# A change to a kernel

A Trainium2 kernel in raw Bass. Each change is traced through the code before it is run; then its result is given, and at the end why.

## The inputs

The reference program's inputs, by name, type and shape:

~~~text
x: float32 [16, 112, 256]
ctx_1024: float32 [16, 375, 256]
L0_xattn_Wq: float32 [256, 256]
L0_xattn_bq: float32 [256]
L0_xattn_Wk: float32 [256, 256]
L0_xattn_bk: float32 [256]
L0_xattn_Wv: float32 [256, 256]
L0_xattn_bv: float32 [256]
L0_xattn_Wo: float32 [256, 256]
L0_xattn_bo: float32 [256]
L0_ffn_classifier_weight: float32 [40, 256]
L0_ffn_e_score_correction_bias: float32 [40]
L0_ffn_gate_up_proj: float32 [40, 256, 256]
L0_ffn_down_proj: float32 [32, 256, 128]
L1_xattn_Wq: float32 [256, 256]
L1_xattn_bq: float32 [256]
L1_xattn_Wk: float32 [256, 256]
L1_xattn_bk: float32 [256]
L1_xattn_Wv: float32 [256, 256]
L1_xattn_bv: float32 [256]
L1_xattn_Wp: float32 [256, 256]
L1_xattn_bp: float32 [256]
L1_ffn_w_gate: float32 [704, 256]
L1_ffn_w_up: float32 [704, 256]
L1_ffn_w_down: float32 [256, 704]
~~~

## The kernel

This version passes the check below. Parts that the changes do not touch are left out, as marked.

~~~python
import numpy as np
import concourse.bass as bass
from concourse import mybir
from contextlib import ExitStack
F32 = mybir.dt.float32
F16 = mybir.dt.float16
U32 = mybir.dt.uint32
ALU = mybir.AluOpType
ACT = mybir.ActivationFunctionType
AX_X = mybir.AxisListType.X
B, S, D = 16, 112, 256
M = 375
KC = 125
NJ = M // KC
H, HD = 16, 16
C2 = D // 128
PAIRS = H // 2
GT, GI = 4, 4
ER, EZ, TOPK, EI = 32, 8, 6, 128
ET = ER + EZ
ESCALE = 2.5
CH = 4
CB = B // CH
CT = CB * S
FI = 704
FCH = [128] * 5 + [64]
NR = 4
ORDER = "R RC RC S RC Rv RC Rv RC RC Ra RvC Ra RvC Ra RCa Ra T aCM aCaCa vv O aaa".replace(" ", "")
EPS = 1e-5
PRED = 1.0 - 2.0 ** -22
MAGIC = 1.5 * 2.0 ** 22
class Chain:
    def __init__(self, eng, sem):
        self.eng, self.sem, self.base, self.i, self.per, self.k = eng, sem, 0, None, 0, 0
    def enter(self, i, per):
        self.i, self.per, self.k = i, per, 0
    def leave(self, trips):
        assert self.k == self.per, f"{self.k} links in a pass, not {self.per}"
        self.base += trips * self.per
        self.i, self.k = None, 0
    def link(self, ins):
        ins.then_inc(self.sem, 1)
        self.k += 1
        if self.i is None:
            self.base += 1
            self.k = 0
            self.eng.wait_ge(self.sem, self.base)
        else:
            self.eng.wait_ge(self.sem, self.i * self.per + (self.base + self.k))
class Tally:
    def __init__(self, eng, name):
        self.eng, self.reg = eng, eng.alloc_register(name)
        eng.reg_mov(self.reg, 0)
    def now(self):
        return self.eng.snap(self.reg, min_val=0, max_val=ER * CH)
    def step(self, n=1):
        self.eng.reg_add(self.reg, self.reg, n)
def build(nc, x, ctxT, attn, wc, ebias, powers, wgu, wdn, fg, fu, fd, out):
    ctx = ExitStack()
    with ctx:
        def sb(name, shape, dt=F32):
            return ctx.enter_context(nc.sbuf_tensor(name, shape, dt))
        def sem(name):
            return ctx.enter_context(nc.semaphore(name))
        kscr = nc.dram_tensor("kscr", (B, 2, D, M), F16, kind="Internal").ap()
        qscr = nc.dram_tensor("qscr", (B, 2, D, S), F16, kind="Internal").ap()
        X = sb("X", [S, B * D])
        ident = sb("ident", [128, 128])
        ident16 = sb("ident16", [128, 128], F16)
        wq = [sb(f"wq{l}", [128, C2, D]) for l in (0, 1)]
        wk = [sb(f"wk{l}", [128, C2, D]) for l in (0, 1)]
        wv = [sb(f"wv{l}", [128, C2, D]) for l in (0, 1)]
        wo = [sb(f"wo{l}", [128, C2, D]) for l in (0, 1)]
        bqk = [sb(f"bqk{l}", [128, 2 * C2]) for l in (0, 1)]
# ... lines 75 to 77 left out
        ctx_sb = [sb(f"ctx{p}", [128, C2, M]) for p in (0, 1)]
# ... lines 79 to 82 left out
        xn = [sb(f"xn{p}", [128, D]) for p in (0, 1)]
        xT = [sb(f"xT{p}", [128, C2, S]) for p in (0, 1)]
        ksp = [sb(f"ksp{p}", [128, 2, C2, M], F16) for p in (0, 1)]
        qsp = [sb(f"qsp{p}", [128, 2, C2, S], F16) for p in (0, 1)]
        Kp = sb("Kp", [128, NR * PAIRS * M], F16)
        Qz = sb("Qz", [128, NR * PAIRS * 2 * S], F16)
        Vx = [sb(f"Vx{p}", [128, NJ, H, 32]) for p in (0, 1)]
# ... lines 90 to 100 left out
        W = sb("W", [128, B * ET])
# ... lines 102 to 110 left out
        masks = sb("masks", [1, 2 * CH], U32)
        wraw = sb("wraw", [128, 6 * D])
        fgT = sb("fgT", [128, C2, FI])
        fuT = sb("fuT", [128, C2, FI])
# ... lines 115 to 120 left out
              for p in (0, 1)]
        probs, biased, gt, eq, cu, c2 = (spare[0:S, B * ET * n:B * ET * (n + 1)].rearrange("q (b e) -> q b e", e=ET)
                                         for n in range(6))
        spare1 = Pr[1][:, :, :, :].rearrange("r j h q -> r (j h q)")
        sg, hf, qh = (spare1[:, FI * n:FI * (n + 1)] for n in range(3))
        xq = spare1[:, 3 * FI:3 * FI + D]
        xqT = spare1[:, 3 * FI + D:3 * FI + D + C2 * S].rearrange("p (c q) -> p c q", c=C2)
        hT = spare1[:, 3 * FI + D + C2 * S:3 * FI + D + (C2 + 6) * S].rearrange("p (c q) -> p c q", c=6)
        qr, qc, wqu = (spare[:, 6 * D * n:6 * D * (n + 1)] for n in range(3))
        ps = ctx.enter_context(nc.psum_tensor("ps", [128, 8, 512], F32))
        psf = ps[:, :, :].rearrange("p k n -> p (k n)")
        LG0, LGW = 2 * 512, 64
        s_w = sem("s_w")
        s_id = sem("s_id")
        s_ms = sem("s_ms")
        s_dch = sem("s_dch")
        s_mv = sem("s_mv")
        s_moe = sem("s_moe")
        s_ctx = [sem(f"s_ctx{p}") for p in (0, 1)]
        s_xn, s_tx, s_xT = sem("s_xn"), sem("s_tx"), sem("s_xT")
        s_km, s_qm = sem("s_km"), sem("s_qm")
        s_kh, s_kl, s_qh, s_ql = sem("s_kh"), sem("s_kl"), sem("s_qh"), sem("s_ql")
        s_kst = [sem(f"s_kst{p}") for p in (0, 1)]
        s_kq = [sem(f"s_kq{p}") for p in (0, 1)]
        s_vc = [sem(f"s_vc{p}") for p in (0, 1)]
# ... lines 146 to 153 left out
        s_gw = [sem(f"s_gw{p}") for p in (0, 1)]
        s_dw = [sem(f"s_dw{p}") for p in (0, 1)]
        s_us, s_uc, s_mk = sem("s_us"), sem("s_uc"), sem("s_mk")
        s_gu, s_si, s_he, s_yd, s_ya = (sem(n) for n in ("s_gu", "s_si", "s_he", "s_yd", "s_ya"))
        s_fw = sem("s_fw")
        s_fq, s_ft, s_fe = sem("s_fq"), sem("s_ft"), sem("s_fe")
        s_zm = sem("s_zm")
        s_zx, s_zt, s_zT = sem("s_zx"), sem("s_zt"), sem("s_zT")
        s_zg, s_zs, s_zh, s_zht, s_zhT, s_zd, s_zy = (sem(n) for n in (
            "s_zg", "s_zs", "s_zh", "s_zht", "s_zhT", "s_zd", "s_zy"))
        s_out = sem("s_out")
        block = ctx.enter_context(nc.Block())
        NW = 16 * (2 * 7 + 1 + 3)
        def kslot(s):
            return (0, 0, 1)[s]
        def qslot(s):
            return (0, 1, 0)[s]
        def load_masks(eng):
            eng.wait_ge(s_mk, 1)
            return [[eng.value_load(masks[0:1, 2 * c + p:2 * c + p + 1], min_val=0, max_val=2 ** (ER // 2) - 1)
                     for p in (0, 1)] for c in range(CH)]
        @block.sync
        def _(sp):
            scratch = sp.alloc_register("sp_scratch")
            for par in (0, 1):
                sp.sem_inc(s_kst[par], 16)
            sp.dma_start(X[:, :].rearrange("q (b d) -> q b d", b=B), x.rearrange("b q d -> q b d")).then_inc(s_w, 16)
            for l in (0, 1):
                a = attn[l]
                for dst, src in ((wq[l], a["wq"]), (wk[l], a["wk"]), (wv[l], a["wv"]), (wo[l], a["wo"])):
                    sp.dma_start(dst[:, :, :], src.rearrange("(c p) o -> p c o", p=128)).then_inc(s_w, 16)
                sp.dma_start(bqk[l][:, :], a["bqk"]).then_inc(s_w, 16)
                sp.dma_start(bv_sb[l][:, :], a["bv"]).then_inc(s_w, 16)
                sp.dma_start(bo_sb[l][:, :], a["bo"]).then_inc(s_w, 16)
            sp.dma_start(wc_sb[:, :, :], wc.rearrange("(c p) o -> p c o", p=128)).then_inc(s_w, 16)
            sp.dma_start(eb_sb[:, :], ebias.partition_broadcast(128)).then_inc(s_w, 16)
            sp.dma_start(pow_sb[:, :], powers).then_inc(s_w, 16)
            for l in (0, 1):
                def load_ctx(b, par):
                    sp.dma_start(ctx_sb[par][:, :, :],
                                 ctxT[bass.ds(b, 1)].rearrange("b (c p) m -> p (b c) m", p=128)).then_inc(s_ctx[par], 16)
                def store_split(b, n, par):
                    for s_part in (s_kh, s_kl, s_qh, s_ql):
                        sp.wait_ge(s_part, n)
                    sp.dma_start(kscr[bass.ds(b, 1)].rearrange("b s (c p) m -> p (b s c) m", p=128),
                                 ksp[par][:, :, :, :].rearrange("p s c m -> p (s c) m")).then_inc(s_kst[par], 16)
                    sp.dma_start(qscr[bass.ds(b, 1)].rearrange("b s (c p) m -> p (b s c) m", p=128),
                                 qsp[par][:, :, :, :].rearrange("p s c m -> p (s c) m")).then_inc(s_kst[par], 16)
                if l == 1:
                    sp.wait_ge(s_moe, 1)
                for par in (0, 1):
                    load_ctx(par, par)
                with sp.Fori(0, B // 2 - 1) as i:
                    for par in (0, 1):
                        n = i * 2 + (B * l + par + 2)
                        sp.wait_ge(s_km, n)
                        load_ctx(i * 2 + (par + 2), par)
                        store_split(i * 2 + par, n, par)
                for par in (0, 1):
                    store_split(B - 2 + par, B * l + B + par, par)
                for par in (0, 1):
                    sp.wait_ge(s_kst[par], 32 * (B // 2) * (l + 1) + 16)
                def load_values_ctx(b, par):
                    sp.dma_start(ctx_sb[par][:, :, :],
                                 ctxT[bass.ds(b, 1)].rearrange("b (c p) m -> p (b c) m", p=128)).then_inc(s_vc[par], 16)
                def work_out(v):
                    if not isinstance(v, int):
                        sp.reg_mov(scratch, v)
                def place(b, n):
                    v = (b & NR - 1) * n
                    work_out(v)
                    return v
                def load_kq(b, par, at):
                    for s in range(3):
                        kd = kscr[bass.ds(b, 1), kslot(s)].rearrange("b (p r) m -> r (b p) m", r=32)
                        sp.dma_start(Kp[32 * s:32 * s + 32, bass.ds(at[0], PAIRS * M)].rearrange(
                            "r (p m) -> r p m", p=PAIRS), kd).then_inc(s_kq[par], 16)
                        for a in (0, 1):
                            qd = qscr[bass.ds(b, 1), qslot(s)].rearrange("b (p a r) m -> a r (b p) m", a=2, r=HD)[a]
                            r0 = 32 * s + HD * a
                            sp.dma_start(Qz[r0:r0 + HD, bass.ds(at[1], PAIRS * 2 * S)].rearrange(
                                "r (p a q) -> r p a q", p=PAIRS, a=2)[:, :, a, :], qd).then_inc(s_kq[par], 16)
                sp.wait_ge(s_mv, 5)
                def places(b):
                    return place(b, PAIRS * M), place(b, PAIRS * 2 * S)
                def flatten(g, at):
                    sp.wait_ge(s_mT, g + 1)
                    for part in (0, 1):
                        sp.dma_start(Qz[96 + part:97 + part, bass.ds(at, PAIRS * 2 * S)].rearrange("o (h q) -> o h q", q=S),
                                     mT[H * part:H * part + H, :]).then_inc(s_fl, 16)
                half = B // 2 * l
# ... lines 245 to 269 left out
                if l == 0:
                    def load_gate_up(e, par):
                        sp.dma_start(wgu_sb[par][:, :, :], wgu[bass.ds(e, 1)].rearrange(
                            "e (c p) o -> p (e c) o", p=128)).then_inc(s_gw[par], 16)
                    def load_down(e, par):
                        sp.dma_start(wdn_sb[par][:, :], wdn[bass.ds(e, 1)].rearrange(
                            "e p o -> p (e o)")).then_inc(s_dw[par], 16)
# ... lines 277 to 281 left out
                    def chunks_of(i, par):
                        return sum((bits[c][par] >> i & 1 for c in range(1, CH)), bits[0][par] >> i & 1)
                    def refill_gate_up(i, par):
                        past_up.step(chunks_of(i, par))
                        sp.wait_ge(s_he, past_up.now() + 2)
                        load_gate_up(i * 2 + (par + 2), par)
                    def refill_down(i, par):
                        past_down.step(chunks_of(i, par))
                        sp.wait_ge(s_ya, past_down.now() + 2)
                        load_down(i * 2 + (par + 2), par)
                    refill_gate_up(0, 0)
                    with sp.Fori(0, ER // 2 - 2) as i:
                        refill_gate_up(i, 1)
                        refill_down(i, 0)
# ... lines 296 to 300 left out
            for n, w in enumerate((fg, fu)):
                if n >= 1:
                    sp.wait_ge(s_fq, n)
                sp.dma_start(wraw[:, 0:5 * D].rearrange("p (t d) -> p t d", d=D),
                             w[0:640, :].rearrange("(t p) d -> p t d", p=128)).then_inc(s_fw, 16)
                sp.dma_start(wraw[0:64, 5 * D:6 * D], w[640:704, :]).then_inc(s_fw, 16)
            sp.wait_ge(s_fq, 2)
            sp.dma_start(wraw[:, 0:2 * FI].rearrange("p (t d) -> p t d", d=FI),
                         fd.rearrange("(t p) d -> p t d", p=128)).then_inc(s_fw, 16)
            with sp.Fori(0, B) as i:
                sp.wait_ge(s_zy, i + 1)
                sp.dma_start(out[bass.ds(i, 1)].rearrange("b q d -> q (b d)"), X[:, bass.ds(i * D, D)]).then_inc(s_out, 16)
            sp.wait_ge(s_out, 16 * B)
        @block.gpsimd
        def _(pool):
            nc.gpsimd.memset(ones[:, :], 1.0).then_inc(s_ms, 1)
            nc.gpsimd.memset(onecol[:, :], 1.0).then_inc(s_ms, 1)
            nc.gpsimd.memset(ident[:, :], 0.0).then_inc(s_id, 1)
            nc.gpsimd.memset(ident16[:, :], 0.0).then_inc(s_id, 1)
            pool.wait_ge(s_id, 2)
            for m in (ident, ident16):
                nc.gpsimd.affine_select(out=m[:, :], in_=m[:, :], compare_op=ALU.not_equal, fill=1.0, base=0,
                                        pattern=[[-1, 128]], channel_multiplier=1).then_inc(s_id, 1)
        @block.tensor
        def _(pe):
            mm = nc.tensor.matmul
            pe.wait_ge(s_w, NW)
            pe.wait_ge(s_id, 4)
            pe.wait_ge(s_ms, 2)
            pe.wait_ge(s_mv, 5)
            pe.sem_inc(s_km, 1)
            for start in (s_tx, s_kh, s_kl, s_qh, s_ql, s_oq, s_y):
                pe.sem_inc(start, 1)
            pe.sem_inc(s_av, 2)
            pe.sem_inc(s_mx, 2)
            pe.sem_inc(s_ex, 2)
            for l in (0, 1):
                g0 = B * l
                if l == 1:
                    pe.wait_ge(s_moe, 1)
                with pe.Fori(0, B // 2) as i:
                    for par in (0, 1):
                        n = i * 2 + (g0 + par + 1)
                        pe.wait_ge(s_xn, n)
                        for c in range(C2):
                            last = nc.tensor.transpose(ps[:, 6 + par, c * S:(c + 1) * S],
                                                       xn[par][0:S, 128 * c:128 * c + 128], ident[0:S, 0:S])
                        last.then_inc(s_tx, 1)
                        pe.wait_ge(s_ctx[par], i * 16 + 16 * (B // 2 * l + 1))
                        pe.wait_ge(s_kl, i * 2 + (g0 + par + 1))
                        for m in range(C2):
                            for c in range(C2):
                                last = mm(ps[:, 2 * par + m, 0:M], wk[l][:, c, 128 * m:128 * m + 128],
                                          ctx_sb[par][:, c, :], start=(c == 0), stop=(c == C2 - 1))
                        last.then_inc(s_km, 1)
                        pe.wait_ge(s_xT, n)
                        for m in range(C2):
                            for c in range(C2):
                                last = mm(ps[:, 4 + par, m * S:(m + 1) * S], wq[l][:, c, 128 * m:128 * m + 128],
                                          xT[par][:, c, :], start=(c == 0), stop=(c == C2 - 1))
                        last.then_inc(s_qm, 1)
                pe.wait_ge(s_ql, g0 + B + 1)
                pe.wait_ge(s_kl, g0 + B + 1)
                pe.wait_ge(s_kh, g0 + B + 1)
                pe.wait_ge(s_qh, g0 + B + 1)
                def kp(g):
                    return (g & NR - 1) * (PAIRS * M)
                def qz(g):
                    return (g & NR - 1) * (PAIRS * 2 * S)
                def score_rows(g, par, h):
                    pe.wait_ge(s_mx, g * H + (h + 1))
                    last = mm(ps[0:S, h % 2, 0:M], Qz[0:96, bass.ds(qz(g) + h * S, S)],
                              Kp[0:96, bass.ds(kp(g) + h // 2 * M, M)],
                              start=True, stop=True)
                    last.then_inc(s_sq, 1)
                def score_cols(g, par, t, j):
                    k = NJ * t + j
                    pe.wait_ge(s_ex, g * (NJ * GT) + (k + 1))
                    for u in (0, 1):
                        p = 2 * t + u
                        last = mm(ps[0:KC, 2 + k % 2, u * 2 * S:(u + 1) * 2 * S],
                                  Kp[0:98, bass.ds(kp(g) + (p * M + j * KC), KC)],
                                  Qz[0:98, bass.ds(qz(g) + 2 * p * S, 2 * S)], start=True, stop=True)
                    last.then_inc(s_st, 1)
                def sum_values(g, par, t, j):
                    if j == 0:
                        pe.wait_ge(s_ex, g * (NJ * GT) + (NJ * (t + 1) + 2))
                    if t == 0 and j == 0:
                        pe.wait_ge(s_ve, g * 2 + 2)
                        pe.wait_ge(s_oq, g + 1)
# ... lines 391 to 396 left out
                def turn_sums(g):
                    pe.wait_ge(s_oe, g + 1)
                    for t in range(GT):
                        last = nc.tensor.transpose(ps[0:S, 4, 128 * t:128 * t + 128], Ot[:, t, :], ident[:, :])
                    last.then_inc(s_to, 1)
                def turn_values(g):
                    pe.wait_ge(s_oq, g + 2)
                    pe.wait_ge(s_y, g + 1)
                    for c in range(C2):
                        last = nc.tensor.transpose(ps[:, 7, D + S * c:D + S * (c + 1)], Oq[0:S, 128 * c:128 * c + 128],
                                                   ident[0:S, 0:S])
                    last.then_inc(s_tn, 1)
                def turn_maxima(g):
                    pe.wait_ge(s_mm, g + 1)
                    nc.tensor.transpose(ps[0:2 * H, 6, 256:256 + S // 2].bitcast(F16), mm16[0:S, :],
                                        ident16[0:S, 0:S]).then_inc(s_mt, 1)
# ... lines 413 to 424 left out
                def project_out(g):
                    pe.wait_ge(s_on, g + 1)
                    mm(ps[0:S, 7, 0:D], ones[0:1, 0:S], bo_sb[l][0:1, :], start=True, stop=False)
                    for c in range(C2):
                        last = mm(ps[0:S, 7, 0:D], On[:, c, :], wo[l][:, c, :], start=False, stop=(c == C2 - 1))
                    last.then_inc(s_ym, 1)
# ... lines 431 to 469 left out
                if l == 0:
                    for start in (s_rt, s_rT2, s_lg):
                        pe.sem_inc(start, 2)
                    def router_turn(b, par):
                        pe.wait_ge(s_rxn, b + 1)
                        pe.wait_ge(s_rT2, b + 1)
                        for c in range(C2):
                            last = nc.tensor.transpose(ps[:, par, c * S:(c + 1) * S],
                                                       xn[par][0:S, 128 * c:128 * c + 128], ident[0:S, 0:S])
                        last.then_inc(s_rt, 1)
                    def logits(b, par):
                        pe.wait_ge(s_rxT, b + 1)
                        for c in range(C2):
                            last = mm(psf[0:S, bass.ds(b * LGW + LG0, ET)], xT[par][:, c, :], wc_sb[:, c, :],
                                      start=(c == 0), stop=(c == C2 - 1))
                        last.then_inc(s_lg, 1)
# ... lines 486 to 494 left out
                    pe.wait_ge(s_rT2, B + 2)
                    mm(ps[0:1, 4, 0:CH * ER], onecol[0:S, :], used[0:S, :], start=True, stop=True).then_inc(s_uc, 1)
                    for start in (s_he, s_ya):
                        pe.sem_inc(start, 2)
# ... lines 499 to 535 left out
            for w, dst in ((0, fgT), (1, fuT), (2, fdT)):
                pe.wait_ge(s_fq, w + 1)
                for a in range(6 if w < 2 else 2):
                    for c in range(C2 if w < 2 else 6):
# ... lines 540 to 543 left out
                        else:
                            src, r, n = wqu[:, a * FI + 128 * c:a * FI + 128 * c + FCH[c]], FCH[c], 128
                        nc.tensor.transpose(ps[0:r, k % 2, 0:n], src, ident[0:n, 0:n]).then_inc(s_ft, 1)
                        k += 1
            pe.wait_ge(s_fe, k)
            def gate_up(i):
# ... lines 550 to 555 left out
                for w, bank in ((fgT, 0), (fuT, 2)):
                    for half_ in (0, 1):
                        for c in range(C2):
                            last = mm(ps[0:S, bank + half_, 0:FI // 2], xqT[:, c, :],
                                      w[:, c, half_ * (FI // 2):(half_ + 1) * (FI // 2)],
                                      start=(c == 0), stop=(c == C2 - 1))
                last.then_inc(s_zg, 1)
            def ffn_down(i):
                pe.wait_ge(s_zh, i + 1)
                for c in range(6):
                    last = nc.tensor.transpose(ps[0:FCH[c], 5 + c // 3, (c % 3) * S:(c % 3 + 1) * S],
                                               qh[0:S, 128 * c:128 * c + FCH[c]], ident[0:S, 0:S])
                last.then_inc(s_zht, 1)
                pe.wait_ge(s_zhT, i * 3 + 3)
                for c in range(6):
                    last = mm(ps[0:S, 7, 0:D], hT[0:FCH[c], c, :], fdT[0:FCH[c], c, :], start=(c == 0), stop=(c == 5))
                last.then_inc(s_zd, 1)
            gate_up(0)
            with pe.Fori(0, B - 1) as i:
                gate_up(i + 1)
                ffn_down(i)
            ffn_down(B - 1)
        @block.scalar
        def _(act):
            A = nc.scalar.activation
            for l in (0, 1):
                g0 = B * l
                if l == 0:
                    act.wait_ge(s_w, NW)
                else:
                    act.wait_ge(s_moe, 1)
                with act.Fori(0, B // 2) as i:
                    for par in (0, 1):
                        n = i * 2 + (g0 + par + 1)
                        act.wait_ge(s_tx, n + 1)
                        A(xT[par][:, :, :].rearrange("p c q -> p (c q)"), ps[:, 6 + par, 0:C2 * S], ACT.Copy).then_inc(s_xT, 1)
                        act.wait_ge(s_km, n + 1)
                        act.wait_ge(s_kst[par], i * 32 + (32 * (B // 2 * l) + 16))
                        for m in range(C2):
                            last = A(ksp[par][:, 0, m, :], ps[:, 2 * par + m, 0:M], ACT.Identity, bias=bqk[l][:, 2 + m:3 + m])
                        last.then_inc(s_kh, 1)
                        act.wait_ge(s_qm, n)
                        for m in range(C2):
                            last = A(qsp[par][:, 0, m, :], ps[:, 4 + par, m * S:(m + 1) * S], ACT.Identity,
                                     bias=bqk[l][:, m:m + 1])
                        last.then_inc(s_qh, 1)
                scale = 0.25 if l == 0 else -0.25
                def exps(g, par, t):
                    for j in range(NJ):
                        k = NJ * t + j
                        act.wait_ge(s_st, g * (NJ * GT) + (k + 1))
                        A(Pr[par][0:KC, j, GI * t:GI * t + GI, :].rearrange("r h q -> r (h q)"),
                          ps[0:KC, 2 + k % 2, 0:GI * S], ACT.Exp, scale=scale).then_inc(s_ex, 1)
                def values_out(g, par):
                    act.wait_ge(s_vm, g + 1)
                    A(Vx[par][0:KC, 0:2, :, 0:HD],
                      ps[0:KC, 5, :].rearrange("r (j h d) -> r j h d", j=2, d=HD), ACT.Copy).then_inc(s_ve, 1)
                    A(Vx[par][0:KC, 2, :, 0:HD], ps[0:KC, 6, 0:D].rearrange("r (h d) -> r h d", d=HD),
                      ACT.Copy).then_inc(s_ve, 1)
                def values_turned(g):
                    act.wait_ge(s_tn, g + 1)
                    for c in range(C2):
                        last = A(On[:, c, :], ps[:, 7, D + S * c:D + S * (c + 1)], ACT.Identity, bias=bv_sb[l][:, c:c + 1])
                    last.then_inc(s_on, 1)
                def batch(g, par, prev, more):
                    act.wait_ge(s_av, g + 1)
                    for t in range(GT):
                        exps(g, par, t)
                        if prev and t == GT - 2:
                            values_turned(g - 1)
                    act.wait_ge(s_av, g + 3)
                    A(Ot[:, :, :].rearrange("r t q -> r (t q)"), ps[:, 4, 0:GT * S], ACT.Copy).then_inc(s_oe, 1)
                    if more:
                        values_out(g + 1, 1 - par)
# ... lines 630 to 636 left out
                if l == 0:
                    with act.Fori(0, B // 2) as i:
                        for par in (0, 1):
                            n = i * 2 + (par + 1)
                            act.wait_ge(s_rt, n + 2)
                            act.wait_ge(s_lg, n)
                            A(xT[par][:, :, :].rearrange("p c q -> p (c q)"), ps[:, par, 0:C2 * S], ACT.Copy).then_inc(s_rxT, 1)
                            for c in range(C2):
                                last = A(xT2[:, c, bass.ds((i * 2 + par) * S, S)], ps[:, par, c * S:(c + 1) * S], ACT.Copy)
                            last.then_inc(s_rT2, 1)
                    act.wait_ge(s_lx, 1)
                    A(probs, probs, ACT.Exp).then_inc(s_xe, 1)
                    bits = load_masks(act)
                    silus_done = Tally(act, "act_silus")
                    with act.Fori(0, ER // 2) as i:
                        for par in (0, 1):
                            for c in range(CH):
                                with act.If(bits[c][par] >> i & 1):
                                    n = silus_done.now()
                                    act.wait_ge(s_gu, n + 1)
                                    A(hE[par][c], ps[:, bass.ds(n & 1, 1), 0:CT].rearrange("p o q -> p (o q)"),
                                      ACT.Silu).then_inc(s_si, 1)
                                    silus_done.step()
            k = 0
            for w, dst in ((0, fgT), (1, fuT), (2, fdT)):
                for a in range(6 if w < 2 else 2):
                    for c in range(C2 if w < 2 else 6):
                        act.wait_ge(s_ft, k + 1)
                        if w < 2:
                            o, r, n = dst[:, c, 128 * a:128 * a + FCH[a]], 128, FCH[a]
                        else:
                            o, r, n = dst[0:FCH[c], c, 128 * a:128 * a + 128], FCH[c], 128
                        A(o, ps[0:r, k % 2, 0:n], ACT.Copy).then_inc(s_fe, 1)
                        k += 1
            def gate(i):
                act.wait_ge(s_zt, i + 1)
                A(xqT[:, :, :].rearrange("p c q -> p (c q)"), ps[:, 4, 0:C2 * S], ACT.Copy).then_inc(s_zT, 1)
                act.wait_ge(s_zg, i + 1)
                A(sg[0:S, :].rearrange("p (a b) -> p a b", a=2), ps[0:S, 0:2, 0:FI // 2], ACT.Silu).then_inc(s_zs, 1)
            def turned(i):
                act.wait_ge(s_zht, i + 1)
                A(hT[:, 0:3, :].rearrange("p c q -> p (c q)"), ps[:, 5, 0:3 * S], ACT.Copy).then_inc(s_zhT, 1)
                A(hT[:, 3:5, :].rearrange("p c q -> p (c q)"), ps[:, 6, 0:2 * S], ACT.Copy).then_inc(s_zhT, 1)
                A(hT[0:64, 5, :], ps[0:64, 6, 2 * S:3 * S], ACT.Copy).then_inc(s_zhT, 1)
            gate(0)
            with act.Fori(0, B - 1) as i:
# ... lines 683 to 686 left out
        def _(dve):
            V = nc.vector
            ch = Chain(dve, s_dch)
            def hold():
                V.memset(junk[:, :], 0.0)
            def norms():
                for b in range(B):
                    last = V.bn_stats(stats[0:S, 6 * b:6 * b + 6], X[:, b * D:(b + 1) * D])
                ch.link(last)
                for b in range(B):
                    last = V.bn_aggr(mv[0:S, 2 * b:2 * b + 2], stats[0:S, 6 * b:6 * b + 6])
                ch.link(last)
                mva = mv[0:S, :].rearrange("p (b e) -> p b e", e=2)
                ch.link(V.tensor_scalar(var[0:S, :], mva[:, :, 1], EPS, None, ALU.add))
                ch.link(V.tensor_scalar(nt[0:S, :].bitcast(U32), var[0:S, :].bitcast(U32), 1, None, ALU.logical_shift_right))
                ch.link(V.tensor_scalar(rstd[0:S, :].bitcast(U32), nt[0:S, :].bitcast(U32), -1.0, float(0x5F3759DF),
                                        ALU.mult, ALU.add))
                for _ in range(4):
                    ch.link(V.tensor_tensor(nt[0:S, :], rstd[0:S, :], rstd[0:S, :], ALU.mult))
                    ch.link(V.tensor_tensor(nt[0:S, :], nt[0:S, :], var[0:S, :], ALU.mult))
                    ch.link(V.tensor_scalar(nt[0:S, :], nt[0:S, :], -0.5, 1.5, ALU.mult, ALU.add))
                    ch.link(V.tensor_tensor(rstd[0:S, :], rstd[0:S, :], nt[0:S, :], ALU.mult))
            def layer_norm(b, dst):
                return V.tensor_scalar(dst[0:S, :], X[:, bass.ds(b * D, D)], mv[0:S, bass.ds(b * 2, 1)],
                                       rstd[0:S, bass.ds(b, 1)], ALU.subtract, ALU.mult)
            def quantise(p, src, dst, nb):
                n = 16 * nb
                blk = lambda t: t[0:p, 0:n].rearrange("p (b e) -> p b e", e=16)
                scb = sc6[0:p, 0:nb].rearrange("p (b o) -> p b o", o=1).broadcast_to([p, nb, 16])
                rcb = rc6[0:p, 0:nb].rearrange("p (b o) -> p b o", o=1).broadcast_to([p, nb, 16])
                ch.link(V.tensor_reduce(amax[0:p, 0:nb], blk(src), AX_X, ALU.max, apply_absolute_value=True))
                ch.link(V.tensor_scalar(sc6[0:p, 0:nb], amax[0:p, 0:nb], 1.0 / 6.0, 1e-12, ALU.mult, ALU.max))
                ch.link(V.reciprocal(rc6[0:p, 0:nb], sc6[0:p, 0:nb]))
                ch.link(V.tensor_tensor(blk(qr), blk(src), rcb, ALU.mult))
                ch.link(V.tensor_scalar(qc[0:p, 0:n].bitcast(U32), qr[0:p, 0:n].bitcast(U32), 0x7F800000, None,
                                        ALU.bitwise_and))
                ch.link(V.tensor_scalar(qc[0:p, 0:n], qc[0:p, 0:n], 1.0, MAGIC, ALU.max, ALU.mult))
                ch.link(V.scalar_tensor_tensor(qr[0:p, 0:n], qr[0:p, 0:n], PRED, qc[0:p, 0:n], ALU.mult, ALU.add))
                ch.link(V.tensor_tensor(qr[0:p, 0:n], qr[0:p, 0:n], qc[0:p, 0:n], ALU.subtract))
                return V.tensor_tensor(blk(dst), blk(qr), scb, ALU.mult)
            for p in (0, 1):
                V.memset(Vx[p][:, :, :, :], 1.0).then_inc(s_mv, 1)
            V.memset(Qz[:, :], 0.0).then_inc(s_mv, 1)
            V.memset(Kp[96:128, :], 1.0).then_inc(s_mv, 1)
            V.memset(wraw[64:128, 5 * D:6 * D], 0.0).then_inc(s_mv, 1)
            dve.wait_ge(s_mv, 5)
            dve.wait_ge(s_w, NW)
            for l in (0, 1):
                g0 = B * l
                norms()
                def split_low(n, par):
                    dve.wait_ge(s_kh, n + 1)
                    for m in range(C2):
                        last = V.scalar_tensor_tensor(ksp[par][:, 1, m, :], ps[:, 2 * par + m, 0:M],
                                                      bqk[l][:, 2 + m:3 + m], ksp[par][:, 0, m, :], ALU.add, ALU.subtract)
                    last.then_inc(s_kl, 1)
                    dve.wait_ge(s_qh, n + 1)
                    for m in range(C2):
                        last = V.scalar_tensor_tensor(qsp[par][:, 1, m, :], ps[:, 4 + par, m * S:(m + 1) * S],
                                                      bqk[l][:, m:m + 1], qsp[par][:, 0, m, :], ALU.add, ALU.subtract)
                    last.then_inc(s_ql, 1)
                layer_norm(0, xn[0]).then_inc(s_xn, 1)
                with dve.Fori(0, B // 2 - 1) as i:
                    for par in (0, 1):
                        n = i * 2 + (g0 + par + 1)
                        dve.wait_ge(s_tx, n)
                        layer_norm(i * 2 + (par + 1), xn[1 - par]).then_inc(s_xn, 1)
                        split_low(n, par)
                dve.wait_ge(s_tx, g0 + B - 1)
                layer_norm(B - 1, xn[1]).then_inc(s_xn, 1)
                split_low(g0 + B - 1, 0)
                split_low(g0 + B, 1)
                red = ALU.max if l == 0 else ALU.min
                def maxima(g, h0, h1):
                    for h in range(h0, h1):
                        dve.wait_ge(s_sq, g * H + (h + 1))
                        V.tensor_reduce(ext[0:S, h:h + 1], ps[0:S, h % 2, 0:M], AX_X, red).then_inc(s_mx, 1)
                def maxima_out(g):
                    dve.wait_ge(s_mx, g * H + (H + 2))
                    ch.link(V.tensor_scalar(mm16[0:S, 0:H], ext[0:S, :], -1.0, None, ALU.mult))
                    V.scalar_tensor_tensor(mm16[0:S, H:2 * H], ext[0:S, :], -1.0, mm16[0:S, 0:H],
                                           ALU.mult, ALU.subtract).then_inc(s_mm, 1)
                    dve.wait_ge(s_mt, g + 1)
                    if not (isinstance(g, int) and g == 0):
                        dve.wait_ge(s_fl, g * 32)
                    V.tensor_copy(mT[0:2 * H, :], ps[0:2 * H, 6, 256:256 + S // 2].bitcast(F16)).then_inc(s_mT, 1)
                def normalise(g):
                    dve.wait_ge(s_to, g + 1)
                    sums = ps[0:S, 4, :].rearrange("q (h e) -> q h e", e=32)
                    ch.link(V.reciprocal(den[0:S, :], sums[:, :, HD]))
                    V.tensor_tensor(Oq[0:S, :].rearrange("q (h d) -> q h d", d=HD), sums[:, :, 0:HD],
                                    den[0:S, :].rearrange("q (h o) -> q h o", o=1).broadcast_to([S, H, HD]),
                                    ALU.mult).then_inc(s_oq, 1)
                def residual(g, b):
                    dve.wait_ge(s_ym, g + 1)
                    xb = X[:, bass.ds(b * D, D)]
                    V.tensor_tensor(xb, xb, ps[0:S, 7, 0:D], ALU.add).then_inc(s_y, 1)
                def batch(g, b, prev, more):
                    if more:
                        maxima(g + 1, 0, 4)
                    if prev:
                        normalise(g - 1)
                    if more:
                        maxima(g + 1, 4, H)
                        maxima_out(g + 1)
                    if prev:
                        residual(g - 1, b - 1)
# ... lines 794 to 805 left out
                if l == 0:
                    norms()
                    with dve.Fori(0, B // 2) as i:
                        for par in (0, 1):
                            dve.wait_ge(s_rt, i * 2 + (par + 1))
                            layer_norm(i * 2 + par, xn[par]).then_inc(s_rxn, 1)
                    dve.wait_ge(s_lg, B + 2)
                    spread = lambda t: t.rearrange("q (b o) -> q b o", o=1).broadcast_to([S, B, ET])
# ... lines 814 to 858 left out
                    def gate_experts(i, par):
                        for c in range(CH):
                            with dve.If(bits[c][par] >> i & 1):
                                n = gated.now()
                                dve.wait_ge(s_si, n + 1)
                                V.tensor_tensor(hE[par][c], hE[par][c],
                                                ps[:, bass.ds((n & 1) + 2, 1), 0:CT].rearrange("p o q -> p (o q)"),
                                                ALU.mult).then_inc(s_he, 1)
                                gated.step()
# ... lines 868 to 903 left out
            for w in range(3):
                dve.wait_ge(s_fw, (32, 64, 80)[w])
                if w >= 1:
                    dve.wait_ge(s_ft, (0, 12, 24)[w])
                quantise(128, wraw, wqu, (96, 96, 88)[w]).then_inc(s_fq, 1)
            dve.wait_ge(s_fe, 36)
            def quantise_x(i):
                ch.link(layer_norm(i, xn[0]))
                if not (isinstance(i, int) and i == 0):
                    dve.wait_ge(s_zt, i)
                quantise(S, xn[0], xq, D // 16).then_inc(s_zx, 1)
            def ffn(i, more):
                dve.wait_ge(s_zs, i + 1)
                hm = V.tensor_tensor(hf[0:S, :].rearrange("p (a b) -> p a b", a=2),
                                     sg[0:S, :].rearrange("p (a b) -> p a b", a=2), ps[0:S, 2:4, 0:FI // 2], ALU.mult)
                hm.then_inc(s_zm, 1)
                dve.wait_ge(s_zm, i + 1)
                quantise(S, hf, qh, FI // 16).then_inc(s_zh, 1)
                if more:
                    quantise_x(i + 2)
                dve.wait_ge(s_zd, i + 1)
                xb = X[:, bass.ds(i * D, D)]
                V.tensor_tensor(xb, xb, ps[0:S, 7, 0:D], ALU.add).then_inc(s_zy, 1)
# ... lines 927 to 935 left out
def kernel(**inputs):
# ... lines 937 to 940 left out
    def give(name, a):
        a = np.ascontiguousarray(a)
        arrays[name] = a
        return nc.dram_tensor(name, a.shape, mybir.dt.from_np(a.dtype), kind="ExternalInput").ap()
    g = {k: np.asarray(v) for k, v in inputs.items()}
    attn = []
    for l, wo in ((0, "o"), (1, "p")):
        p = f"L{l}_xattn_"
        bias = np.stack([g[p + "bq"][:128], g[p + "bq"][128:], g[p + "bk"][:128], g[p + "bk"][128:]], axis=1)
# ... lines 950 to 959 left out
    out = nc.dram_tensor("out", (B, S, D), F32, kind="ExternalOutput").ap()
# ... lines 961 to 964 left out
~~~

## The check

Each version is built for the chip and then run in the instruction-level simulator with its race detector on. The run must end, and the outputs must be finite and agree with the reference within bounds. A version can fail by a data race, a semaphore race, a deadlock, NaN or inf, wrong values, a read of memory that it has not written, or a refusal by the build. The simulator fills memory that was never written with NaN and refuses most reads of bytes that still belong to an earlier tile.

## Change 1, to the kernel above

~~~diff
--- before.py
+++ after.py
@@ -130,6 +130,8 @@
         ps = ctx.enter_context(nc.psum_tensor("ps", [128, 8, 512], F32))
         psf = ps[:, :, :].rearrange("p k n -> p (k n)")
         LG0, LGW = 2 * 512, 64
+        s_w0 = sem("s_w0")
+        s_x = sem("s_x")
         s_w = sem("s_w")
         s_id = sem("s_id")
         s_ms = sem("s_ms")
@@ -163,7 +165,7 @@
             "s_zg", "s_zs", "s_zh", "s_zht", "s_zhT", "s_zd", "s_zy"))
         s_out = sem("s_out")
         block = ctx.enter_context(nc.Block())
-        NW = 16 * (2 * 7 + 1 + 3)
+        NW0, NW = 16 * 3, 16 * (4 + 7 + 3)
         def kslot(s):
             return (0, 0, 1)[s]
         def qslot(s):
@@ -177,21 +179,31 @@
             scratch = sp.alloc_register("sp_scratch")
             for par in (0, 1):
                 sp.sem_inc(s_kst[par], 16)
-            sp.dma_start(X[:, :].rearrange("q (b d) -> q b d", b=B), x.rearrange("b q d -> q b d")).then_inc(s_w, 16)
+            def load_ctx(b, par):
+                sp.dma_start(ctx_sb[par][:, :, :],
+                             ctxT[bass.ds(b, 1)].rearrange("b (c p) m -> p (b c) m", p=128)).then_inc(s_ctx[par], 16)
+            def weight(dst, src, done):
+                sp.dma_start(dst[:, :, :], src.rearrange("(c p) o -> p c o", p=128)).then_inc(done, 16)
+            weight(wk[0], attn[0]["wk"], s_w0)
+            load_ctx(0, 0)
+            sp.dma_start(X[:, :].rearrange("q (b d) -> q b d", b=B), x.rearrange("b q d -> q b d")).then_inc(s_x, 16)
+            weight(wq[0], attn[0]["wq"], s_w0)
+            sp.dma_start(bqk[0][:, :], attn[0]["bqk"]).then_inc(s_w0, 16)
+            load_ctx(1, 1)
             for l in (0, 1):
                 a = attn[l]
-                for dst, src in ((wq[l], a["wq"]), (wk[l], a["wk"]), (wv[l], a["wv"]), (wo[l], a["wo"])):
-                    sp.dma_start(dst[:, :, :], src.rearrange("(c p) o -> p c o", p=128)).then_inc(s_w, 16)
-                sp.dma_start(bqk[l][:, :], a["bqk"]).then_inc(s_w, 16)
+                if l == 1:
+                    weight(wq[1], a["wq"], s_w)
+                    weight(wk[1], a["wk"], s_w)
+                    sp.dma_start(bqk[1][:, :], a["bqk"]).then_inc(s_w, 16)
+                weight(wv[l], a["wv"], s_w)
+                weight(wo[l], a["wo"], s_w)
                 sp.dma_start(bv_sb[l][:, :], a["bv"]).then_inc(s_w, 16)
                 sp.dma_start(bo_sb[l][:, :], a["bo"]).then_inc(s_w, 16)
             sp.dma_start(wc_sb[:, :, :], wc.rearrange("(c p) o -> p c o", p=128)).then_inc(s_w, 16)
             sp.dma_start(eb_sb[:, :], ebias.partition_broadcast(128)).then_inc(s_w, 16)
             sp.dma_start(pow_sb[:, :], powers).then_inc(s_w, 16)
             for l in (0, 1):
-                def load_ctx(b, par):
-                    sp.dma_start(ctx_sb[par][:, :, :],
-                                 ctxT[bass.ds(b, 1)].rearrange("b (c p) m -> p (b c) m", p=128)).then_inc(s_ctx[par], 16)
                 def store_split(b, n, par):
                     for s_part in (s_kh, s_kl, s_qh, s_ql):
                         sp.wait_ge(s_part, n)
@@ -201,16 +213,19 @@
                                  qsp[par][:, :, :, :].rearrange("p s c m -> p (s c) m")).then_inc(s_kst[par], 16)
                 if l == 1:
                     sp.wait_ge(s_moe, 1)
-                for par in (0, 1):
-                    load_ctx(par, par)
-                with sp.Fori(0, B // 2 - 1) as i:
                     for par in (0, 1):
-                        n = i * 2 + (B * l + par + 2)
-                        sp.wait_ge(s_km, n)
-                        load_ctx(i * 2 + (par + 2), par)
-                        store_split(i * 2 + par, n, par)
-                for par in (0, 1):
-                    store_split(B - 2 + par, B * l + B + par, par)
+                        load_ctx(par, par)
+                sp.wait_ge(s_km, B * l + 2)
+                load_ctx(2, 0)
+                with sp.Fori(0, B // 2 - 2) as i:
+                    for par in (0, 1):
+                        sp.wait_ge(s_km, i * 2 + (B * l + par + 3))
+                        load_ctx(i * 2 + (par + 3), 1 - par)
+                        store_split(i * 2 + par, i * 2 + (B * l + par + 2), par)
+                sp.wait_ge(s_km, B * l + B - 1)
+                load_ctx(B - 1, 1)
+                for b in range(B - 4, B):
+                    store_split(b, B * l + b + 2, b % 2)
                 for par in (0, 1):
                     sp.wait_ge(s_kst[par], 32 * (B // 2) * (l + 1) + 16)
                 def load_values_ctx(b, par):
@@ -321,13 +336,17 @@
             for m in (ident, ident16):
                 nc.gpsimd.affine_select(out=m[:, :], in_=m[:, :], compare_op=ALU.not_equal, fill=1.0, base=0,
                                         pattern=[[-1, 128]], channel_multiplier=1).then_inc(s_id, 1)
+            for p in (0, 1):
+                nc.gpsimd.memset(Vx[p][:, :, :, :], 1.0).then_inc(s_mv, 1)
+            nc.gpsimd.memset(Qz[:, :], 0.0).then_inc(s_mv, 1)
+            pool.wait_ge(s_mv, 3)
+            nc.gpsimd.memset(Kp[96:128, :], 1.0).then_inc(s_mv, 1)
+            pool.wait_ge(s_mv, 4)
+            nc.gpsimd.memset(wraw[64:128, 5 * D:6 * D], 0.0).then_inc(s_mv, 1)
         @block.tensor
         def _(pe):
             mm = nc.tensor.matmul
-            pe.wait_ge(s_w, NW)
             pe.wait_ge(s_id, 4)
-            pe.wait_ge(s_ms, 2)
-            pe.wait_ge(s_mv, 5)
             pe.sem_inc(s_km, 1)
             for start in (s_tx, s_kh, s_kl, s_qh, s_ql, s_oq, s_y):
                 pe.sem_inc(start, 1)
@@ -338,27 +357,49 @@
                 g0 = B * l
                 if l == 1:
                     pe.wait_ge(s_moe, 1)
-                with pe.Fori(0, B // 2) as i:
-                    for par in (0, 1):
-                        n = i * 2 + (g0 + par + 1)
-                        pe.wait_ge(s_xn, n)
+                else:
+                    pe.wait_ge(s_w0, NW0)
+                def turn_x(g, par):
+                    pe.wait_ge(s_xn, g + 1)
+                    for c in range(C2):
+                        last = nc.tensor.transpose(ps[:, 6 + par, c * S:(c + 1) * S],
+                                                   xn[par][0:S, 128 * c:128 * c + 128], ident[0:S, 0:S])
+                    last.then_inc(s_tx, 1)
+                def project_keys(g, par, nctx):
+                    pe.wait_ge(s_ctx[par], nctx)
+                    if not (isinstance(g, int) and g == 0):
+                        pe.wait_ge(s_kl, g)
+                    for m in range(C2):
                         for c in range(C2):
-                            last = nc.tensor.transpose(ps[:, 6 + par, c * S:(c + 1) * S],
-                                                       xn[par][0:S, 128 * c:128 * c + 128], ident[0:S, 0:S])
-                        last.then_inc(s_tx, 1)
-                        pe.wait_ge(s_ctx[par], i * 16 + 16 * (B // 2 * l + 1))
-                        pe.wait_ge(s_kl, i * 2 + (g0 + par + 1))
-                        for m in range(C2):
-                            for c in range(C2):
-                                last = mm(ps[:, 2 * par + m, 0:M], wk[l][:, c, 128 * m:128 * m + 128],
-                                          ctx_sb[par][:, c, :], start=(c == 0), stop=(c == C2 - 1))
-                        last.then_inc(s_km, 1)
-                        pe.wait_ge(s_xT, n)
-                        for m in range(C2):
-                            for c in range(C2):
-                                last = mm(ps[:, 4 + par, m * S:(m + 1) * S], wq[l][:, c, 128 * m:128 * m + 128],
-                                          xT[par][:, c, :], start=(c == 0), stop=(c == C2 - 1))
-                        last.then_inc(s_qm, 1)
+                            last = mm(ps[:, 2 * par + m, 0:M], wk[l][:, c, 128 * m:128 * m + 128],
+                                      ctx_sb[par][:, c, :], start=(c == 0), stop=(c == C2 - 1))
+                    last.then_inc(s_km, 1)
+                def project_queries(g, par):
+                    pe.wait_ge(s_xT, g + 1)
+                    if not (isinstance(g, int) and g == 0):
+                        pe.wait_ge(s_ql, g)
+                    for m in range(C2):
+                        for c in range(C2):
+                            last = mm(ps[:, 4 + par, m * S:(m + 1) * S], wq[l][:, c, 128 * m:128 * m + 128],
+                                      xT[par][:, c, :], start=(c == 0), stop=(c == C2 - 1))
+                    last.then_inc(s_qm, 1)
+                first = 16 * (B // 2 * l + 1)
+                project_keys(g0, 0, first)
+                turn_x(g0, 0)
+                turn_x(g0 + 1, 1)
+                project_queries(g0, 0)
+                with pe.Fori(0, B // 2 - 1) as i:
+                    for k in (1, 2):
+                        g = i * 2 + (g0 + k)
+                        project_keys(g, k % 2, i * 16 + (first + 16 * (k // 2)))
+                        turn_x(g + 1, 1 - k % 2)
+                        project_queries(g, k % 2)
+                project_keys(g0 + B - 1, 1, first + 16 * (B // 2 - 1))
+                project_queries(g0 + B - 1, 1)
+                if l == 0:
+                    pe.wait_ge(s_w, NW)
+                    pe.wait_ge(s_ms, 2)
+                    pe.wait_ge(s_mv, 5)
                 pe.wait_ge(s_ql, g0 + B + 1)
                 pe.wait_ge(s_kl, g0 + B + 1)
                 pe.wait_ge(s_kh, g0 + B + 1)
@@ -581,24 +622,39 @@
             for l in (0, 1):
                 g0 = B * l
                 if l == 0:
-                    act.wait_ge(s_w, NW)
+                    act.wait_ge(s_w0, NW0)
                 else:
                     act.wait_ge(s_moe, 1)
-                with act.Fori(0, B // 2) as i:
-                    for par in (0, 1):
-                        n = i * 2 + (g0 + par + 1)
-                        act.wait_ge(s_tx, n + 1)
-                        A(xT[par][:, :, :].rearrange("p c q -> p (c q)"), ps[:, 6 + par, 0:C2 * S], ACT.Copy).then_inc(s_xT, 1)
-                        act.wait_ge(s_km, n + 1)
-                        act.wait_ge(s_kst[par], i * 32 + (32 * (B // 2 * l) + 16))
-                        for m in range(C2):
-                            last = A(ksp[par][:, 0, m, :], ps[:, 2 * par + m, 0:M], ACT.Identity, bias=bqk[l][:, 2 + m:3 + m])
-                        last.then_inc(s_kh, 1)
-                        act.wait_ge(s_qm, n)
-                        for m in range(C2):
-                            last = A(qsp[par][:, 0, m, :], ps[:, 4 + par, m * S:(m + 1) * S], ACT.Identity,
-                                     bias=bqk[l][:, m:m + 1])
-                        last.then_inc(s_qh, 1)
+                def x_turned(g, par):
+                    act.wait_ge(s_tx, g + 2)
+                    A(xT[par][:, :, :].rearrange("p c q -> p (c q)"), ps[:, 6 + par, 0:C2 * S], ACT.Identity).then_inc(s_xT, 1)
+                def keys_high(g, i, par):
+                    act.wait_ge(s_km, g + 2)
+                    act.wait_ge(s_kst[par], i * 32 + (32 * (B // 2 * l) + 16))
+                    for m in range(C2):
+                        last = A(ksp[par][:, 0, m, :], ps[:, 2 * par + m, 0:M], ACT.Identity, bias=bqk[l][:, 2 + m:3 + m])
+                    last.then_inc(s_kh, 1)
+                def queries_high(g, par):
+                    act.wait_ge(s_qm, g + 1)
+                    for m in range(C2):
+                        last = A(qsp[par][:, 0, m, :], ps[:, 4 + par, m * S:(m + 1) * S], ACT.Identity,
+                                 bias=bqk[l][:, m:m + 1])
+                    last.then_inc(s_qh, 1)
+                keys_high(g0, 0, 0)
+                x_turned(g0, 0)
+                x_turned(g0 + 1, 1)
+                queries_high(g0, 0)
+                with act.Fori(0, B // 2 - 1) as i:
+                    for k in (1, 2):
+                        g = i * 2 + (g0 + k)
+                        keys_high(g, i + k // 2, k % 2)
+                        x_turned(g + 1, 1 - k % 2)
+                        queries_high(g, k % 2)
+                keys_high(g0 + B - 1, B // 2 - 1, 1)
+                queries_high(g0 + B - 1, 1)
+                if l == 0:
+                    act.wait_ge(s_w, NW)
+                    act.wait_ge(s_mv, 5)
                 scale = 0.25 if l == 0 else -0.25
                 def exps(g, par, t):
                     for j in range(NJ):
@@ -724,13 +780,7 @@
                 ch.link(V.scalar_tensor_tensor(qr[0:p, 0:n], qr[0:p, 0:n], PRED, qc[0:p, 0:n], ALU.mult, ALU.add))
                 ch.link(V.tensor_tensor(qr[0:p, 0:n], qr[0:p, 0:n], qc[0:p, 0:n], ALU.subtract))
                 return V.tensor_tensor(blk(dst), blk(qr), scb, ALU.mult)
-            for p in (0, 1):
-                V.memset(Vx[p][:, :, :, :], 1.0).then_inc(s_mv, 1)
-            V.memset(Qz[:, :], 0.0).then_inc(s_mv, 1)
-            V.memset(Kp[96:128, :], 1.0).then_inc(s_mv, 1)
-            V.memset(wraw[64:128, 5 * D:6 * D], 0.0).then_inc(s_mv, 1)
-            dve.wait_ge(s_mv, 5)
-            dve.wait_ge(s_w, NW)
+            dve.wait_ge(s_x, 16)
             for l in (0, 1):
                 g0 = B * l
                 norms()
@@ -745,17 +795,20 @@
                         last = V.scalar_tensor_tensor(qsp[par][:, 1, m, :], ps[:, 4 + par, m * S:(m + 1) * S],
                                                       bqk[l][:, m:m + 1], qsp[par][:, 0, m, :], ALU.add, ALU.subtract)
                     last.then_inc(s_ql, 1)
-                layer_norm(0, xn[0]).then_inc(s_xn, 1)
+                for b in (0, 1):
+                    layer_norm(b, xn[b]).then_inc(s_xn, 1)
+                if l == 0:
+                    dve.wait_ge(s_w0, NW0)
+                split_low(g0, 0)
                 with dve.Fori(0, B // 2 - 1) as i:
-                    for par in (0, 1):
-                        n = i * 2 + (g0 + par + 1)
-                        dve.wait_ge(s_tx, n)
-                        layer_norm(i * 2 + (par + 1), xn[1 - par]).then_inc(s_xn, 1)
-                        split_low(n, par)
-                dve.wait_ge(s_tx, g0 + B - 1)
-                layer_norm(B - 1, xn[1]).then_inc(s_xn, 1)
-                split_low(g0 + B - 1, 0)
-                split_low(g0 + B, 1)
+                    for k in (1, 2):
+                        g = i * 2 + (g0 + k)
+                        dve.wait_ge(s_tx, g + 1)
+                        layer_norm(i * 2 + (k + 1), xn[1 - k % 2]).then_inc(s_xn, 1)
+                        split_low(g, k % 2)
+                split_low(g0 + B - 1, 1)
+                if l == 0:
+                    dve.wait_ge(s_w, NW)
                 red = ALU.max if l == 0 else ALU.min
                 def maxima(g, h0, h1):
                     for h in range(h0, h1):
~~~

### Trace

1. Hunks in order.
 - Semaphores: `s_w0` and `s_x` are new.
 - Totals: `NW0` = 48, and `NW` falls from 288 to 224.
 - SP loads: wk[0], ctx 0, X, wq[0], bqk[0], ctx 1 go first, on `s_w0`, `s_ctx`, `s_x`; the other weights stay on `s_w`.
 - SP layer loop: context loads run one batch further ahead of `store_split`; `ctx_sb`, `s_km`, `s_kst`.
 - Pool: takes over the memsets of Vx, Qz, Kp and wraw, on `s_mv`.
 - PE: the projection loop is split into `turn_x`, `project_keys`, `project_queries`; banks 0-3, 4-5, 6-7; waits are indexed by g instead of n.
 - ACT: the same split into `x_turned`, `keys_high`, `queries_high`, also indexed by g.
 - DVE: its memsets go, `s_x` replaces `s_w`, two layer norms run first, and `split_low` is called with g.

2. Weight counts. `s_w0` receives wk[0], wq[0], bqk[0]: 3 × 16 = 48 = `NW0`. `s_w` receives wv, wo, bv, bo for layer 0 (4), seven for layer 1, and wc, ebias, powers (3): 14 × 16 = 224 = `NW`. Each wait is for the full sum; the Trainium skill's DMA Bandwidth & Descriptors page warns that with several DMAs in flight on one semaphore a smaller count can be filled by a later DMA. X has `s_x` alone, and DVE waits for 16. These agree.

3. Pool memsets. Vx[0], Vx[1] and Qz bring `s_mv` to 3; Kp follows `wait_ge(s_mv, 3)` and wraw follows `wait_ge(s_mv, 4)`, so 5 means all five. GpSimd writes only SBUF here, which is legal. SP still holds `sp.wait_ge(s_mv, 5)` before loading Kp and Qz. PE and ACT wait for 5 after their projections, where Vx, Kp and Qz are first needed. wraw's pad rows 64-127 at columns 5*D.. are disjoint from the loaded rows 0-63 there.

4. SP context loop. `s_km` starts at 1 by `pe.sem_inc(s_km, 1)`, so after keys(g) it is g+2. `load_ctx(2, 0)` follows `s_km >= 2`: keys(0) done. In the loop, i=0 par=0: `s_km >= 3`, keys(1) done, load 3 into ctx 1. At i=3 par=1: `s_km >= 10`, keys(8) done, load 10 into ctx 0. Last, i=5 par=1: `s_km >= 14`, keys(12) done, load 14. Then `s_km >= 15` gives keys(13), and load 15 goes into ctx 1. Stores cover 0..11 in the loop and 12..15 after it. Each `store_split(b, b+2)` waits for all four parts at b+2, which is 1 + (b+1): batch b included. The counts close.

5. PE bank reuse. `project_keys(g)` waits `s_kl >= g`. With a start of 1 that is g-1 splits, batches 0..g-2, which covers the earlier user of banks 2*par and 2*par+1. `project_queries(g)` waits `s_ql >= g`, likewise for bank 4+par. For `turn_x(g+1)`, bank 6+par was last read by `x_turned(g-1)`; PE waited for that at `s_xT >= g` in `project_queries(g-1)`. xT: `x_turned(g+1)` comes after `queries_high(g-1)`, which waited `s_qm >= g`. These depend on `s_kl` and `s_ql` being raised only after honest splits, which step 7 examines.

6. ACT waits. `keys_high(g)` waits `s_km >= g+2`: keys(g) done. `queries_high(g)` waits `s_qm >= g+1`, and `s_qm` starts at 0: queries(g) done. `x_turned(g)` waits `s_tx >= g+2` with a start of 1: its transpose is done. The shift from n to g was carried through here. `s_kst` has 16 to begin with and 32 per pair: for g=2, i=1, 48, store 0 done.

7. DVE's `split_low`: is the same shift carried through? No hunk alters its waits. They stay `dve.wait_ge(s_kh, n + 1)` and `dve.wait_ge(s_qh, n + 1)`. Formerly the argument was `n = i * 2 + (g0 + par + 1)`, that is g+1, so the wait was `s_kh >= g+2`. The last old calls, `split_low(g0 + B - 1, 0)` and `split_low(g0 + B, 1)`, show the same one-based count, for batches 14 and 15. The new calls are `split_low(g0, 0)`, `split_low(g, k % 2)` and `split_low(g0 + B - 1, 1)`: zero-based.
 The start value is unchanged: `for start in (s_tx, s_kh, s_kl, s_qh, s_ql, s_oq, s_y): pe.sem_inc(start, 1)`.

8. By hand, g=0: DVE waits `s_kh >= 1`. PE's opening `sem_inc` alone meets it, before any matmul. DVE then reads `ps[:, 0..1, 0:M]` and `ksp[0][:, 0, m, :]`. PE's keys(0) writes those banks and ACT's `keys_high(0)` writes that ksp half. DVE's other waits are `s_x` (a DMA), `s_w0` (DMAs), and its own chain. None follows keys(0) or `keys_high(0)`. The long norms may happen to put DVE later, but that is timing, not order.
 The query half: `s_qh >= 1` is met in the same way, while queries(0) still needs the transposes of xn, an ACT copy, four matmuls and ACT. DVE may read bank 4 and qsp[0] before anything is written there.

9. A middle trip, g=7: DVE waits `s_tx >= 8` (transposes 0..6), then `s_kh >= 8`, meaning `keys_high` for 0..6. Batch 7's high half in ksp[1], and its banks 2 and 3, have no order before DVE's read. Last, g=15: `s_kh >= 16` gives 0..14 only. Layer 1: g=16 waits for 17, reached already at the end of layer 0. Every call is one short.
 The early `s_kl` also lets SP's `store_split` see its low parts too soon, though `s_kh` and `s_qh` still guard the high parts.

10. PSUM at once: the PSUM page calls ACT and DVE, or PE and DVE, on one bank × quadrant a collision, reads against reads included. DVE at g can meet PE writing or ACT reading the same bank, since nothing holds them apart.

11. Remaining places. xn reuse: writing batch g+1 waits `s_tx >= g+1`, transposes up to g-1; sound. `ACT.Identity` in place of Copy takes legal operands. Does `s_kh >= 1` have two possible setters? ACT's first increment follows `s_km >= 2`, after PE's `sem_inc(s_kh)`, so the setter is fixed.

12. Weighing. The certain fault is DVE's missing order against PE's bank writes and ACT's ksp write, present from the first split on every schedule. Reading unwritten qsp or PSUM, and wrong low halves, depend on timing and come later. The forecast is that the race detector stops at `split_low(g0, 0)` on banks 0-1 or ksp[0].

Verdict before the run: it fails with a data race (chance of passing: 4 in 100).

### Result

The version failed with a data race.

~~~text
PsumBankConflict: PSUM bank conflict (core 0): DVE READ(ps) and the earlier PE WRITE(ps) both use PSUM bank 0, partitions 0-31, and nothing orders them: the earlier instruction is PE instruction #2 and engine DVE is only synchronized with PE instructions through #0.
Prior Instruction I-1263 :  PE Matmult out=[dt.float32@ps_set:[[4096, 128], [1, 375]]] in=[dt.float32@ctx0_set+375:[[750, 128], [1, 375]], dt.float32@wk0_set+256:[[512, 128], [1, 128]]] start_tensor_calc=False stop_tensor_calc=True tile_size=(128, 128) tile_position=(0, 0) 
Current Instruction I-6871 : DVE TensorScalarPtr wait:S[s_kh]>=1 out=[dt.float16@ksp0_set+750:[[1500, 128], [1, 375]]] in=[dt.float32@ps_set:[[4096, 128], [1, 375]], dt.float32@bqk0_set+2:[[4, 128], [1, 1]], dt.float16@ksp0_set:[[1500, 128], [1, 375]]] op0=AluOpType.add reverse0=False op1=AluOpType.subtract reverse1=False apply_transpose=False is_tensor_scalar_addr=False is_scalar_tensor_tensor=True is_tensor_tensor_scan=False negate_second_output=False 
~~~

## Trying a fix

Steps 7 and 8 found this fault: `S[s_kh]>=1` on instruction I-6871 is the wait of `split_low(g0, 0)`, and I-1263 writes bank 0 in `project_keys`, with DVE synchronized only through PE #0. The zero-based calls need `n + 2` in both of DVE's waits.

~~~diff
--- before.py
+++ after.py
@@ -786,10 +786,10 @@
                 norms()
                 def split_low(n, par):
-                    dve.wait_ge(s_kh, n + 1)
+                    dve.wait_ge(s_kh, n + 2)
                     for m in range(C2):
                         last = V.scalar_tensor_tensor(ksp[par][:, 1, m, :], ps[:, 2 * par + m, 0:M],
                                                       bqk[l][:, 2 + m:3 + m], ksp[par][:, 0, m, :], ALU.add, ALU.subtract)
                     last.then_inc(s_kl, 1)
-                    dve.wait_ge(s_qh, n + 1)
+                    dve.wait_ge(s_qh, n + 2)
                     for m in range(C2):
                         last = V.scalar_tensor_tensor(qsp[par][:, 1, m, :], ps[:, 4 + par, m * S:(m + 1) * S],
~~~

With a start of 1, `s_kh` and `s_qh` reach g+2 once ACT has finished batch g, so each split follows both PE's bank writes and ACT's high half. No deadlock arises: PE's keys(g) and queries(g) need only splits up to g-2, and the last wait, 33, is reached. The remaining risk is a later fault hidden by this one, such as an order on Pool's memsets or reused buffers in left-out lines. Chance of passing: 87 in 100.

The patched version passed the check.

The pass confirms that `n + 2` in both waits closes the reported conflict, and that no second fault stood behind it in the simulator; the patched version was not run on a chip. The patch cures the fault. It adds no more order than each split needs and gives up nothing of the change. The `s_qh` line was not tested apart from the `s_kh` line. Passing the batch plus one at the three calls would give the same waits.

## Why change 1 failed

A wait for at least a count orders a reader only after the increments it has to count, so a start value must be added to the producer's total. Here `pe.sem_inc(start, 1)` leaves batch g finished at g + 2. Before the change, the argument g + 1 made `n + 1` exactly that. Change 1 passes g and leaves the waits alone, so each split waits only for batch g - 1.

The Trainium skill's PSUM page says that the hardware does not arbitrate such an overlap: it raises `PSUM_COLLISION` and can return wrong data. A stale `ksp` or PSUM read would also spoil the low half, so a chip can be harmed, depending on timing.

The trace in hindsight. The forecast was right. Step 7 decided it, by setting the unchanged waits beside the new zero-based calls, and step 8 worked out the wait at g = 0 that the message then showed. Recounted, and holding: 48 and 224 for the weights, 8 at g = 7 (batches 0 to 6), 16 at g = 15 (0 to 14), 17 at g = 16. The run named DVE against PE on bank 0; the `s_qh` half and the `ksp` read were not reported. The pass of the patched version, with only these two waits altered, agrees in the simulator with the bank, `s_km` and memset orders of steps 3 to 6. Step 3's first use of `Vx` partly rests on left-out lines. On step 9's remark about `store_split`: its wait for b + 2 on `s_kl` still counts the split of batch b, so the store reads the low half after it is written, and only the content can be wrong.

To carry over. When a software pipeline is re-indexed from a one-based count to a zero-based batch, recount every wait in every helper that takes the index, including helpers the diff leaves untouched, with the semaphore's starting increment included.
